# A change to a kernel

A Trainium2 kernel in Tile. Each change is traced through the code before it is run; then its result is given, and at the end why.

## The inputs

The reference program's inputs, by name, type and shape:

~~~text
x: float32 [1250, 512]
src: int32 [41250]
dst: int32 [41250]
L0_gnn_W1: float32 [512, 1024]
L0_gnn_att_src1: float32 [8, 128]
L0_gnn_att_dst1: float32 [8, 128]
L0_gnn_b1: float32 [1024]
L0_gnn_W2: float32 [1024, 512]
L0_gnn_att_src2: float32 [8, 64]
L0_gnn_att_dst2: float32 [8, 64]
L0_gnn_b2: float32 [512]
L1_gnn_Wq: float32 [2, 512, 512]
L1_gnn_bq: float32 [2, 512]
L1_gnn_Wk: float32 [2, 512, 512]
L1_gnn_Wv: float32 [2, 512, 512]
L1_gnn_Wo: float32 [2, 512, 512]
L1_gnn_bo: float32 [2, 512]
L1_gnn_W1: float32 [2, 256, 512]
L1_gnn_b1: float32 [2, 256]
L1_gnn_W2: float32 [2, 512, 256]
L1_gnn_b2: float32 [2, 512]
L1_gnn_g1: float32 [2, 512]
L1_gnn_beta1: float32 [2, 512]
L1_gnn_g2: float32 [2, 512]
L1_gnn_beta2: float32 [2, 512]
L1_gnn_ln_g: float32 [512]
L1_gnn_ln_b: float32 [512]
~~~

## The kernel

This version passes the check below. Parts that the changes do not touch are left out, as marked.

~~~python
import math
from contextlib import ExitStack
import concourse.bass as bass
import concourse.tile as tile
from concourse import mybir
from concourse._compat import with_exitstack
from concourse.masks import make_identity
F32 = mybir.dt.float32
F32R = mybir.dt.float32r
BF = mybir.dt.bfloat16
FP16 = mybir.dt.float16
I32 = mybir.dt.int32
AF = mybir.ActivationFunctionType
OP = mybir.AluOpType
AX = mybir.AxisListType
PSUM = bass.MemoryType.PSUM
DRAM = bass.MemoryType.DRAM
N = 1250
P = 125
NT = 10
D = 512
E = 41250
H = 8
NCK = 323
BIG = 1e30
PCS = ((0, 512), (512, 1024), (1024, 1250))
W = 25
NW = N // W
B = 5
SL = N // B
def band(k):
    lo, hi = [], []
    for n in (k * W, (k + 1) * W):
        p = n / N
        m, sd = 33.0 * n, math.sqrt(40000.0 * p * (1 - p))
        lo.append(m - 4.5 * sd - 4)
        hi.append(m + 4.5 * sd + 4)
    return max(0, int(lo[0] // 128)), min(NCK, int(-(-hi[1] // 128)))
def dap(t, off, ap):
    return bass.AP(tensor=t.tensor, offset=t.offset + off, ap=ap)
class Engines:
    def __init__(self, tc):
        self.tc = tc
        self.pin = False
        self.vector, self.scalar, self.tensor = (self.Queue(self, e) for e in (tc.nc.vector, tc.nc.scalar, tc.nc.tensor))
    class Queue:
        def __init__(self, owner, engine):
            self.owner, self.engine = owner, engine
        def __getattr__(self, name):
            f = getattr(self.engine, name)
            def call(*a, **k):
                i = f(*a, **k)
                if self.owner.pin:
                    self.owner.tc.keep_in_program_order(i)
                return i
            return call
@with_exitstack
def gnn(ctx: ExitStack, tc: tile.TileContext, x, xT, esrc, edst, W1, W1T, A1b, b1r, W2, W2T, A2b, b2r,
        WqT, WkT, WvT, WoT, F1T, F2T, vec, lnr, out):
    nc = tc.nc
    def sb(name, side=None):
        kw = {} if side is None else {"side": side}
        return tc.tile_pool(name=name, bufs=1, reuse_waits="tile", **kw)
    def psp(name):
        return tc.tile_pool(name=name, bufs=1, space=PSUM, reuse_waits="tile")
    eng = Engines(tc)
    const = ctx.enter_context(tc.tile_pool(name="const", bufs=1))
    dram = ctx.enter_context(tc.tile_pool(name="dram", bufs=1, space=DRAM))
    Cd = dram.tile([N * N], F32, name="Cd")
    Ld = dram.tile([N * N], F32, name="Ld")
    ad = [dram.tile([16 * N], F32, name=f"ad{i}") for i in range(2)]
    x1d = dram.tile([N, D], F32, name="x1d")
    xtd = dram.tile([4, 128, N], F32, name="xtd")
    Dd = dram.tile([NT * P * P], F32, name="Dd")
    qkd = [[dram.tile([4, 128, N], F32, name=f"{n}{i}") for n in ("qh", "ql", "kh", "kl")] for i in range(2)]
    eng.scalar.preload_act_table_set("natural_log_exp_and_others")
    ident = const.tile([128, 128], F32, name="ident")
    make_identity(nc, ident)
    identr = const.tile([128, 128], F32R, name="identr")
    eng.vector.tensor_copy(identr, ident)
    ones = const.tile([128, 1], F32, name="ones")
    eng.vector.memset(ones, 1.0)
    eps18 = const.tile([128, 1], F32, name="eps18")
    eng.vector.memset(eps18, 1e-18)
    eps5 = const.tile([128, 1], F32, name="eps5")
    eng.vector.memset(eps5, 1e-5)
    big = const.tile([128, 1], F32, name="big")
    eng.vector.memset(big, BIG)
    sel = const.tile([2, 128], F32, name="sel")
    selr = const.tile([2, 128], F32, name="selr")
    nc.gpsimd.iota(selr.rearrange("p (a b) -> p a b", a=2), pattern=[[1, 2], [0, 64]], base=0,
                   channel_multiplier=-1, allow_small_or_imprecise_dtypes=True)
    eng.vector.tensor_scalar(sel, selr, 0.0, None, op0=OP.is_equal)
    vecs = const.tile([128, vec.shape[1]], F32, name="vecs")
    def vcol(name, l, m):
        o = {"bq": 0, "bo": 8, "f2": 16, "g1": 24, "e1": 32, "g2": 40, "e2": 48, "f1": 56}[name]
        w = 2 if name == "f1" else 4
        return vecs[:, o + l * w + m:o + l * w + m + 1]
    def split(hi, lo, src, scale=None, pin=None):
        a = eng.scalar.activation(hi, src, AF.Copy, scale=1.0 if scale is None else scale)
        if scale is None:
            b = eng.vector.tensor_tensor(lo, src, hi.bitcast(F32), op=OP.subtract)
        else:
            b = eng.vector.scalar_tensor_tensor(lo, src, scale, hi.bitcast(F32), op0=OP.mult, op1=OP.subtract)
        if pin is not None:
            pin(a)
            pin(b)
    def mm3(ps, pairs, first=True, last=True):
        n = len(pairs)
        for i, (a, b) in enumerate(pairs):
            for q, (u, v) in enumerate(((0, 0), (0, 1), (1, 0))):
                eng.tensor.matmul(ps, a[u], b[v], start=first and i == 0 and q == 0,
                                 stop=last and i == n - 1 and q == 2)
    def load_w(pool, stage, dram_ap, kc, n, name, scale=None, bufs=4, aug=None):
        na = n + (0 if aug is None else aug.shape[-1])
        hi = pool.tile([128, kc, na], F32R, name=name + "_hi")
        lo = pool.tile([128, kc, na], F32R, name=name + "_lo")
        for k in range(kc):
            raw = stage.tile([128, n], F32, name=name + "_raw", tag="stage", bufs=bufs)
            nc.sync.dma_start(raw, dram_ap[k * 128:(k + 1) * 128, :])
            split(hi[:, k, 0:n], lo[:, k, 0:n], raw, scale)
            if aug is not None:
                split(hi[:, k, n:], lo[:, k, n:], aug[:, k, :])
        return hi, lo
    def rowcopy(dst, t, n):
        eng.vector.tensor_copy(dst, t[:16, :n, :P])
    def a_rows(acol, arow, adram, tile_of):
        for g in range(3):
            n = min(4, NT - 4 * g)
            t = tile_of()
            for j in range(n):
                eng.tensor.transpose(t[:16, j, :P], acol[:, 4 * g + j, :], ident[:P, :P])
            eng.scalar.activation(arow[:, 500 * g:500 * g + P * n].rearrange("p (a b) -> p a b", b=P), t[:16, :n, :P], AF.Copy)
        nc.sync.dma_start(adram.rearrange("(a b) -> a b", a=16), arow)
    def bcast_row(ab, adram, h, q=nc.sync):
        q.dma_start(ab[:, h, :], dap(adram, h * N, [[0, P], [1, N]]))
    def combine(pool, tag, bufs, ps, A, WT, kc, cc, dst):
        ab_ = pool.tile([128, cc, 16], F32, name=f"ab_{kc}")
        nc.sync.dma_start(ab_, A.rearrange("(c p) a -> p c a", p=128))
        for c in range(cc):
            wt = pool.tile([128, N], F32, name="wt", tag=tag, bufs=bufs)[:, 0:kc * 128]
            nc.sync.dma_start(wt, WT[c * 128:(c + 1) * 128, :])
            for k in range(kc):
                eng.tensor.matmul(ps[:, k, :], wt[:, k * 128:(k + 1) * 128], ab_[:, c, :],
                                 start=(k == 0 and c == 0), stop=(c == cc - 1), skip_group_check=True)
        eng.scalar.activation(dst, ps, AF.Copy)
    hx_pool = sb("hx", "right")
    hxp = hx_pool.__enter__()
    hext = hxp.tile([P, NT, 1024], F32, name="hext")
    acol = hxp.tile([P, NT, 16], F32, name="acol")
    cp_pool = sb("cp", "right")
    cp = cp_pool.__enter__()
    def counts(j):
        cr = cp.tile([P, N], F32, name="cr", bufs=2)
        nc.sync.dma_start(cr, dap(Cd, j * P * N, [[N, P], [1, N]]))
        return cr
    def neg_log(dst, src, tmp):
        eng.scalar.activation(tmp, src, AF.Ln, bias=eps18[:P])
        eng.scalar.activation(dst, src, AF.Identity, scale=-2 * BIG, bias=big[:P])
        eng.vector.scalar_tensor_tensor(dst, tmp, -1.0, dst, op0=OP.mult, op1=OP.max)
    def prep(j, cr, ln):
        lo, hi = j * P, (j + 1) * P
        cb = cp.tile([P, 3, P], F32, name="cb", bufs=1)
        first = eng.vector.tensor_copy(cb[:, 0], cr[:, lo:hi])
        if j == 1:
            tc.keep_in_program_order(first)
        eng.vector.tensor_tensor(cr[:, lo:hi], cr[:, lo:hi], ident[:P, :P], op=OP.add)
        neg_log(cr, cr, ln)
        neg_log(cb[:, 1], cb[:, 0], cb[:, 2])
        o = j * P * N
        if lo:
            nc.sync.dma_start(dap(Ld, o, [[N, P], [1, lo]]), cr[:, 0:lo])
        if hi < N:
            nc.sync.dma_start(dap(Ld, o + hi, [[N, P], [1, N - hi]]), cr[:, hi:])
        nc.sync.dma_start(dap(Ld, o + lo, [[N, P], [1, P]]), cb[:, 1])
        nc.sync.dma_start(dap(Dd, j * P * P, [[P, P], [1, P]]), cr[:, lo:hi])
        return cr
    with sb("px", "right") as px, sb("pa") as pa, psp("pspa") as pp:
        ei = pa.tile([128, 2, NCK], I32, name="ei")
        nc.sync.dma_start(ei[:, 0], esrc)
        nc.sync.dma_start(ei[:, 1], edst)
        ef = pa.tile([128, 2, NCK], F32, name="ef")
        eng.vector.tensor_copy(ef, ei)
        hi5 = pa.tile([128, NCK], F32, name="hi5")
# ... lines 185 to 187 left out
        lo5 = pa.tile([128, NCK], F32, name="lo5")
        eng.vector.scalar_tensor_tensor(lo5, hi5, -float(SL), ef[:, 0], op0=OP.mult, op1=OP.add)
        nlo5 = pa.tile([128, NCK], F32, name="nlo5")
        eng.vector.tensor_scalar(nlo5, lo5, -1.0, None, op0=OP.mult)
        key = pa.tile([128, NCK], F32, name="key")
        eng.vector.scalar_tensor_tensor(key, ef[:, 1], float(B), hi5, op0=OP.mult, op1=OP.add)
        io_i = pa.tile([128, SL], I32, name="io_i")
        nc.gpsimd.iota(io_i, pattern=[[1, SL]], base=0, channel_multiplier=0)
        io = pa.tile([128, SL], FP16, name="io")
        eng.vector.tensor_copy(io, io_i)
        iw = pa.tile([128, 128, 18], FP16, name="iw")
        eng.vector.tensor_copy(iw, io[:, 0:128, None].to_broadcast([128, 128, 18]))
        nc.sync.dma_start(vecs, vec)
        csum = pa.tile([P, NW // 2], F32, name="csum")
        Ls = {}
        def win(k, ps):
            c0, c1 = band(k)
            n = c1 - c0
            kr = pa.tile([128, 18], FP16, name="kr", bufs=3)
            eng.vector.tensor_scalar(kr[:, :n], key[:, c0:c1], -float(P * k), None, op0=OP.add)
            K = pa.tile([128, 128, n], BF, name="K", bufs=3)
            eng.vector.tensor_tensor(K, iw[:, :, :n], kr[:, None, :n].to_broadcast([128, 128, n]), op=OP.is_equal)
            for c in range(c0, c1):
                if c not in Ls:
                    Ls[c] = pa.tile([128, SL], BF, name="L", bufs=22)
                    if c % 3 == 2:
                        la = pa.tile([128, SL], FP16, name="la", bufs=3)
# ... lines 215 to 219 left out
        def windows(k0, k1):
            for kk in range(k0, k1):
                ps = pp.tile([128, 2, SL], F32, name="cps", bufs=2)
                for u in range(2):
                    win(2 * kk + u, ps[:, u, :])
                ps = ps[:P]
                ct = pa.tile([P, 2, SL], F32, name="ct", bufs=3)
                eng.scalar.activation(ct, ps, AF.Copy, accum_out=csum[:, kk:kk + 1])
                nc.sync.dma_start(dap(Cd, 2 * kk * P * SL, [[SL, P], [P * SL, 2], [1, SL]]), ct)
        def raw_tile():
            return pa.tile([128, N], F32, name="raw", bufs=3)
        raw = raw_tile()
        windows(0, 2)
        A1s = pa.tile([128, 4, 16], F32, name="A1s")
        combine(pa, "raw", 3, pp.tile([128, 4, 16], F32, name="A1p"), A1b, W1T, 4, 8, A1s)
        xh = px.tile([128, 4, N], F32R, name="xh")
        xl = px.tile([128, 4, N], F32R, name="xl")
# ... lines 237 to 240 left out
        W1h = px.tile([128, 4, 1040], F32R, name="W1h")
        W1l = px.tile([128, 4, 1040], F32R, name="W1l")
# ... lines 243 to 247 left out
        arow = pa.tile([16, N], F32, name="arow")
        for c0, c1 in PCS:
            ps = pp.tile([128, 512], F32, name="pp", bufs=4)
# ... lines 251 to 254 left out
        def proj1(i):
            s = slice(i * P, (i + 1) * P)
            for c0, c1 in ((0, 352), (352, 704), (704, 1040)):
                ps = pp.tile([P, 512], F32, name="pp", bufs=4)
                pv = ps[:, :c1 - c0]
                mm3(pv, [((xh[:, k, s], xl[:, k, s]), (W1h[:, k, c0:c1], W1l[:, k, c0:c1])) for k in range(4)])
                b = 16 if c0 == 0 else 0
                if b:
                    eng.scalar.activation(acol[:, i, :], pv[:, 0:16], AF.Copy)
                eng.scalar.activation(hext[:, i, c0 + b - 16:c1 - 16], pv[:, b:], AF.Copy)
        EARLY = 3
# ... lines 266 to 269 left out
        csr = pa.tile([P, 1], F32, name="csr")
        eng.vector.tensor_reduce(csr, csum, axis=AX.X, op=OP.add)
        cst = pp.tile([1, 1], F32, name="cst", tag="A1p")
        eng.tensor.matmul(cst, csr, ones[:P, :], start=True, stop=True)
        bad_f = pa.tile([1, 1], F32, name="bad_f")
        eng.vector.tensor_scalar(bad_f, cst, float(E), None, op0=OP.not_equal)
        bad = pa.tile([1, 1], I32, name="bad")
        eng.vector.tensor_copy(bad, bad_f)
        rv = nc.values_load(bad[0:1, 0:1], min_val=0, max_val=1)
        with tc.If(rv > 0):
            kw = pa.tile([128, NCK], F32, name="kw")
            eng.vector.tensor_copy(kw, key)
            with tc.For_i(0, NW, 1) as k:
                ps = pp.tile([P, SL], F32, name="fps", tag="cps", bufs=2)
                for c in range(NCK):
                    L = pa.tile([128, SL], BF, name="L", bufs=22)
                    eng.vector.tensor_scalar(L, io, lo5[:, c:c + 1], None, op0=OP.is_equal)
                    K = pa.tile([128, P], BF, name="Kf", tag="K", bufs=3)
                    eng.vector.tensor_scalar(K, io[:, :P], kw[:, c:c + 1], None, op0=OP.is_equal)
                    eng.tensor.matmul(ps, K, L, start=(c == 0), stop=(c == NCK - 1))
                ct = pa.tile([P, SL], F32, name="fct", tag="ct", bufs=3)
# ... lines 291 to 293 left out
        for i in range(EARLY, NT):
            if i == EARLY:
                cr = counts(0)
            if i == EARLY + 2:
                L0 = prep(0, cr, cp.tile([P, N], F32, name="cr", bufs=2))
            proj1(i)
    class Gat:
        def __init__(self, pool, psum, ab, acol):
            self.p, self.pp, self.ab, self.acol = pool, psum, ab, acol
            self.bias = {}
            self.nb = pool.tile([P, NT, 2, H], F32, name="nb")
        def prepare(self, j=None):
            js = slice(0, NT) if j is None else slice(j, j + 1)
            for v, sc in enumerate((-1.0, -0.8)):
                i = eng.vector.tensor_scalar(self.nb[:, js, v], self.acol[:, js, H:2 * H], sc, None, op0=OP.mult)
                if j:
                    tc.keep_in_program_order(i)
        def logits(self, j, heads, Lt):
            O, am = self.masked(j, heads, Lt)
            bs, steps = self.shift(j, heads, am)
            for f in steps:
                f()
            return O, bs
        def masked(self, j, heads, Lt):
            n = len(heads)
            am = self.p.tile([P, n], F32, name="am", bufs=3)
            O = {}
            for u, h in enumerate(heads):
                O[h] = self.p.tile([P, N], F32, name="O", bufs=self.nO)
                eng.vector.tensor_tensor_reduce(out=O[h], in0=self.ab[:, h, :], in1=Lt, scale=1.25, scalar=-3e38,
                                               op0=OP.subtract, op1=OP.max, accum_out=am[:, u:u + 1])
            return O, am
        def shift(self, j, heads, am):
            n, h0 = len(heads), heads[0]
            bs = self.p.tile([P, n], F32, name="bs", bufs=3)
            tt = self.p.tile([P, n], F32, name="tt", bufs=2)
            return bs, [lambda: eng.vector.scalar_tensor_tensor(tt, am, -0.8, self.nb[:, j, 1, h0:h0 + n],
                                                                op0=OP.mult, op1=OP.add),
                        lambda: eng.vector.scalar_tensor_tensor(bs, am, -0.16, tt, op0=OP.mult, op1=OP.min)]
        def probs(self, j, h, O, bias, den):
            self.mix(j, h, O)
            self.exp(O, bias, den)
        def mix(self, j, h, O):
            eng.vector.scalar_tensor_tensor(O, self.ab[:, h, :], self.nb[:, j, 0, h:h + 1], O, op0=OP.min, op1=OP.subtract)
        def exp(self, O, bias, den):
            eng.scalar.activation(O, O, AF.Exp, scale=-0.8, bias=bias, accum_out=den)
    def transpose_p(pp, src, dst, engines=("a", "a")):
        transposed_out(transposed(pp, src), dst, engines)
    def transposed(pp, src):
        ts = []
        for b, (i0, i1) in enumerate(((0, 8), (8, 10))):
            t = pp.tile([P, 2, 512] if b == 0 else [P, 1, 512], F32, name="ptA" if b == 0 else "ptB",
                        bufs=transpose_p.bufs[b])
            for i in range(i0, i1):
                u = i - i0
                eng.tensor.transpose(t[:, u // 4, (u % 4) * P:(u % 4 + 1) * P], src[:, i * P:(i + 1) * P], ident[:P, :P])
            ts.append((t, i0, i1))
        return ts
    def transposed_out(ts, dst, engines=("a", "a")):
        for b, (t, i0, i1) in enumerate(ts):
            n = min(4, i1 - i0)
            sv = t[:, :, 0:n * P].rearrange("p a (b c) -> p a b c", c=P)
            dv = dst(i0, i1).rearrange("p (a b) c -> p a b c", b=n)
            if engines[b] == "a":
                eng.scalar.activation(dv, sv, AF.Copy)
            else:
                eng.vector.tensor_copy(dv, sv)
    h2_pool = sb("h2")
    h2p = h2_pool.__enter__()
    hext2 = h2p.tile([P, NT, D], F32, name="hext2")
    acol2 = h2p.tile([P, NT, 16], F32, name="acol2")
    with sb("g1") as gp, psp("psg1") as pp:
        ab1 = gp.tile([P, H, N], F32, name="ab1")
        G = Gat(gp, pp, ab1, acol)
        G.nO = 4
        transpose_p.bufs = (2, 1)
        st = {}
        def weights():
            b1t = st["b1t"] = gp.tile([P, 1024], F32, name="b1t")
            b2t = st["b2t"] = gp.tile([P, D], F32, name="b2t")
            nc.sync.dma_start(b1t, dap(b1r, 0, [[0, P], [1, 1024]]))
            nc.sync.dma_start(b2t, dap(b2r, 0, [[0, P], [1, D]]))
            A2s = gp.tile([128, 8, 16], F32, name="A2s")
            ab_ = gp.tile([128, 4, 16], F32, name="ab_")
            nc.sync.dma_start(ab_, A2b.rearrange("(c p) a -> p c a", p=128))
            ps = pp.tile([128, 8, 16], F32, name="A2p", tag="pj", bufs=1)
            W2h = gp.tile([128, 8, 528], F32R, name="W2h")
            W2l = gp.tile([128, 8, 528], F32R, name="W2l")
            st["W2"] = (W2h, W2l)
            def comb(c):
                wt = gp.tile([128, 1024], F32, name="wt", bufs=2)
                nc.sync.dma_start(wt, W2T[c * 128:(c + 1) * 128, :])
                for k in range(8):
                    eng.tensor.matmul(ps[:, k, :], wt[:, k * 128:(k + 1) * 128], ab_[:, c, :],
                                     start=(k == 0 and c == 0), stop=(c == 3), skip_group_check=True)
                if c == 3:
                    eng.scalar.activation(A2s, ps, AF.Copy)
                    split(W2h[:, :, D:], W2l[:, :, D:], A2s)
            def load(k):
                raw = gp.tile([128, 1024], F32, name="wt", bufs=2)[:, 0:D]
                nc.sync.dma_start(raw, W2[k * 128:(k + 1) * 128, :])
                split(W2h[:, k, 0:D], W2l[:, k, 0:D], raw)
            return [lambda c=c: comb(c) for c in range(4)] + [lambda k=k: load(k) for k in range(8)]
        def proj2(j, hh, hl, hf):
            W2h, W2l = st["W2"]
            c0, c1 = 264 * hf, 264 * hf + 264
            ps = pp.tile([P, 512], F32, name="pj", bufs=1)
            pv = ps[:, :c1 - c0]
            mm3(pv, [((hh[:, k, :], hl[:, k, :]), (W2h[:, k, c0:c1], W2l[:, k, c0:c1])) for k in range(8)])
            e1 = min(c1, D)
            eng.vector.tensor_tensor(hext2[:, j, c0:e1], pv[:, :e1 - c0], st["b2t"][:, c0:e1], op=OP.add)
            if c1 > D:
                eng.scalar.activation(acol2[:, j, :], pv[:, D - c0:], AF.Copy)
        def probs(n):
            j, h = divmod(n, 8)
# ... lines 409 to 418 left out
            if h == 4 and j + 1 < NT:
                st["Ln"] = prep(j + 1, st.pop("cr"), gp.tile([P, N], F32, name="ln", bufs=1))
            if h % 2 == 0:
                st["O"], st["bs"] = G.logits(j, [h, h + 1], st["L"])
                st["den", n // 2] = gp.tile([P, 2], F32, name="den", bufs=4)
            O = st["O"][h]
# ... lines 425 to 427 left out
        def tr(n):
            PT = gp.tile([P, NT, P], F32, name="PT", bufs=2)
            transpose_p(pp, st.pop(("P", n)), lambda a, b_: PT[:, a:b_, :])
            st["PT", n] = PT
        fill = []
        def pv(n):
            j, h = divmod(n, 8)
            PT = st.pop(("PT", n))
            if h % 4 == 0:
                st["acc"] = pp.tile([P, 512], F32, name="acc", bufs=1)
                st["y"] = gp.tile([P, 512], F32, name="y", bufs=1)
            acc, y = st["acc"], st["y"]
            o = (h % 4) * 128
            for i in range(NT):
                eng.tensor.matmul(acc[:, o:o + 128], PT[:, i, :], hext[:, i, h * 128:(h + 1) * 128],
                                 start=(i == 0), stop=(i == NT - 1), skip_group_check=True)
            if h % 2:
                den = st.pop(("den", n // 2))
# ... lines 446 to 448 left out
                eng.vector.tensor_tensor(y[:, o:o + 256].rearrange("p (a b) -> p a b", a=2),
                                        acc[:, o:o + 256].rearrange("p (a b) -> p a b", a=2),
                                        den[:, :, None].to_broadcast([P, 2, 128]), op=OP.mult)
                hb = 512 * (h // 4) + o
                eng.vector.tensor_tensor(y[:, o:o + 256], y[:, o:o + 256], st["b1t"][:, hb:hb + 256], op=OP.add)
            if h == 3:
                st["hl", j] = (gp.tile([128, 8, P], F32R, name="hh", bufs=1), gp.tile([128, 8, P], F32R, name="hl", bufs=1))
            if h % 4 == 3:
                fill.append(lambda: hidden(j, h // 4, y))
            if h == 7:
                fill.append(lambda: proj2(j, *st["hl", j], 0))
                fill.append(lambda: proj2(j, *st.pop(("hl", j)), 1))
        def hidden(j, q, y):
            hh, hl = st["hl", j]
            t = pp.tile([128, 4, P], F32, name="yt", bufs=1)
            for u in range(4):
                eng.tensor.transpose(t[:, u, :], y[:, u * 128:(u + 1) * 128], ident[:P, :P])
            k = slice(4 * q, 4 * q + 4)
            eng.scalar.activation(hh[:, k, :], t, AF.Relu)
            eng.vector.scalar_tensor_tensor(hl[:, k, :], t, 0.0, hh[:, k, :].bitcast(F32), op0=OP.max, op1=OP.subtract)
        U = 8 * NT
        for n in range(U + 3):
            if n < 2:
                with tc.high_priority():
                    probs(n)
            elif n < U:
                probs(n)
            if n == 3:
# ... lines 477 to 486 left out
        arow2 = gp.tile([16, N], F32, name="arow2", tag="ln", bufs=1)
        a_rows(acol2, arow2, ad[1], lambda: pp.tile([128, 4, 128], F32, name="psT", tag="yt", bufs=1))
    cp_pool.__exit__(None, None, None)
    hx_pool.__exit__(None, None, None)
    def rstd(pool, dst, var, n):
        np_ = var.shape[0]
        t = pool.tile([128, n], F32, name="rs_t", bufs=2)[:np_]
        y = pool.tile([128, n], F32, name="rs_y", bufs=2)[:np_]
        eng.scalar.activation(t, var, AF.Ln, bias=eps5[:np_])
        eng.scalar.activation(y, t, AF.Exp, scale=-0.5)
        eng.vector.scalar_tensor_tensor(t, var, 1e-5, y, op0=OP.add, op1=OP.mult)
        eng.vector.scalar_tensor_tensor(t, t, -0.5, y, op0=OP.mult, op1=OP.mult)
        eng.vector.scalar_tensor_tensor(dst, t, 1.5, y, op0=OP.add, op1=OP.mult)
    def stats(pool, src, dst):
        n = src.shape[-1]
        w = {512: 512, 1250: 250}[n]
        st_ = pool.tile([128, n // w, 6], F32, name="bst", bufs=2)[:src.shape[0]]
        for i in range(n // w):
            eng.vector.bn_stats(st_[:, i, :], src[:, i * w:(i + 1) * w])
        eng.vector.bn_aggr(dst, st_.rearrange("p a b -> p (a b)"))
    ahp = ctx.enter_context(sb("ahp", "right"))
    ah = ahp.tile([128, 4, N], F32R, name="ah")
    al = ahp.tile([128, 4, N], F32R, name="al")
    w0_pool = sb("w0", "right")
    w0 = w0_pool.__enter__()
    bqn = const.tile([128, 8], F32, name="bqn")
    eng.vector.tensor_scalar(bqn, vecs[:, 0:8], -0.125, None, op0=OP.mult)
    def qk_evac(pool, l, isq, m, c0, c1, ps):
        qh, ql, kh, kl = qkd[l]
        w = 512 if l else 2 * P
        th = pool.tile([128, w], F32R, name="th", bufs=4)[:, :c1 - c0]
        tl = pool.tile([128, w], F32R, name="tl", bufs=4)[:, :c1 - c0]
        bq = bqn[:, 4 * l + m:4 * l + m + 1]
        def hi():
            if isq:
                eng.scalar.activation(th, ps, AF.Identity, bias=bq)
            else:
                eng.scalar.activation(th, ps, AF.Copy)
            nc.sync.dma_start((qh if isq else kh)[m][:, c0:c1], th.bitcast(F32))
        def lo():
            if isq:
                eng.vector.scalar_tensor_tensor(tl, ps, bq, th.bitcast(F32), op0=OP.add, op1=OP.subtract)
            else:
                eng.vector.tensor_tensor(tl, ps, th.bitcast(F32), op=OP.subtract)
            nc.sync.dma_start((ql if isq else kl)[m][:, c0:c1], tl.bitcast(F32))
        return hi, lo
    with sb("g2") as gp, psp("psg2") as pp:
        ab2 = gp.tile([P, H, N], F32, name="ab2")
        G = Gat(gp, pp, ab2, acol2)
        G.nO = 4
        transpose_p.bufs = (2, 1)
        st = {}
        at_unit = {}
        def later(d, kind, f):
            at_unit.setdefault((st["n"] + d, kind), []).append(f)
        def load_l(j):
            Lt = gp.tile([P, N], F32, name="Lt", bufs=2)
            nc.sync.dma_start(Lt, dap(Ld, j * P * N, [[N, P], [1, N]]))
            nc.sync.dma_start(Lt[:, j * P:(j + 1) * P], dap(Dd, j * P * P, [[P, P], [1, P]]))
            return Lt
        def masked(b):
            j, m = divmod(b, 4)
            if b == 0:
                st["Ln"] = load_l(0)
                for h in range(H):
                    bcast_row(ab2, ad[1], h)
            if m == 0:
                st["L"] = st.pop("Ln")
                if j + 1 < NT:
                    st["Ln"] = load_l(j + 1)
                st["den", j] = gp.tile([P, H], F32, name="den", bufs=3)
            st["P", b], st["am"] = G.masked(j, [2 * m, 2 * m + 1], st["L"])
        def mix(b, u):
            h = 2 * (b % 4) + u
            G.mix(b // 4, h, st["P", b][h])
        def exp(b, u):
            h = 2 * (b % 4) + u
            G.exp(st["P", b][h], st["bs", b][:, u:u + 1], st["den", b // 4][:, h:h + 1])
        def tr(b):
            st.pop(("bs", b))
            Ps = st.pop(("P", b))
            PT = st["PT", b] = gp.tile([P, NT, 2, P], F32, name="PT", bufs=2)
            for u, h in enumerate(Ps):
                for i0, i1 in ((0, 4), (4, 8), (8, 10)):
                    t = pp.tile([P, 4, P], F32, name="pt", bufs=4)[:, 0:i1 - i0]
                    for i in range(i0, i1):
                        eng.tensor.transpose(t[:, i - i0], Ps[h][:, i * P:(i + 1) * P], ident[:P, :P])
                    eng.scalar.activation(PT[:, i0:i1, u], t, AF.Copy)
        def pv(b):
            j, m = divmod(b, 4)
            PT = st.pop(("PT", b))
            o = pp.tile([128, P], F32, name="o", bufs=1)
            for i in range(NT):
                for u in range(2):
                    c = (2 * m + u) * 64
                    eng.tensor.matmul(o[64 * u:64 * u + 64], hext2[:, i, c:c + 64], PT[:, i, u],
                                      start=(i == 0), stop=(i == NT - 1))
            ot = gp.tile([128, P], F32, name="ot", bufs=2)
            def turn_o():
                if m == 0:
                    st["nat", j] = pp.tile([P, D], F32, name="nat", bufs=1)
                eng.tensor.transpose(st["nat", j][:, 128 * m:128 * m + 128], ot, ident)
                if m == 3:
                    finish(j)
            later(1, "a", lambda: eng.scalar.activation(ot, o, AF.Copy))
            later(1, "t", turn_o)
        def finish(j):
            y = gp.tile([P, D], F32, name="y", bufs=2)
            sc = gp.tile([P, 8], F32, name="sc", bufs=2)
            xj = gp.tile([P, D], F32, name="xj", bufs=1)
            js = slice(j * P, (j + 1) * P)
            def norm_rows():
                nat = st.pop(("nat", j))
                rd = st.pop(("den", j))
                return [
                    lambda: eng.vector.tensor_scalar(rd, rd, 1e-16, None, op0=OP.add),
                    lambda: eng.vector.reciprocal(rd, rd),
                    lambda: eng.vector.tensor_tensor_reduce(
                        out=y.rearrange("p (a b) -> p a b", a=8), in0=nat.rearrange("p (a b) -> p a b", a=8),
                        in1=rd[:, :, None].to_broadcast([P, 8, 64]), scale=1.0, scalar=-3e38, op0=OP.mult, op1=OP.max,
                        accum_out=sc[:, 7:8]),
                    lambda: eng.vector.tensor_scalar(sc[:, 0:1], sc[:, 7:8], -1.0, None, op0=OP.mult)]
            def log_sum():
                ej = gp.tile([P, D], F32, name="ej", bufs=1)
                eng.scalar.activation(ej, y, AF.Exp, bias=sc[:, 0:1], accum_out=sc[:, 1:2])
                eng.scalar.activation(sc[:, 2:3], sc[:, 1:2], AF.Ln)
            def residual():
                return [
                    lambda: eng.vector.tensor_tensor(sc[:, 2:3], sc[:, 0:1], sc[:, 2:3], op=OP.subtract),
                    lambda: eng.vector.scalar_tensor_tensor(y, y, sc[:, 2:3], xj, op0=OP.add, op1=OP.add),
                    lambda: stats(gp, y, sc[:, 3:5])]
            def root():
                t = st["rs_t"] = gp.tile([P, 2], F32, name="rs_t", bufs=2)
                eng.scalar.activation(t[:, 0:1], sc[:, 4:5], AF.Ln, bias=eps5[:P])
                eng.scalar.activation(t[:, 1:2], t[:, 0:1], AF.Exp, scale=-0.5)
            def shift():
                t = st.pop("rs_t")
                def f(d, a, c, b, o):
                    return lambda: eng.vector.scalar_tensor_tensor(d, a, c, b, op0=o, op1=OP.mult)
                return [f(t[:, 0:1], sc[:, 4:5], 1e-5, t[:, 1:2], OP.add), f(t[:, 0:1], t[:, 0:1], -0.5, t[:, 1:2], OP.mult),
                        f(sc[:, 5:6], t[:, 0:1], 1.5, t[:, 1:2], OP.add), f(sc[:, 6:7], sc[:, 3:4], -1.0, sc[:, 5:6], OP.mult)]
            def scale():
                eng.scalar.activation(y, y, AF.Identity, scale=sc[:, 5:6], bias=sc[:, 6:7])
                nc.sync.dma_start(x1d[js, :], y)
            def turn():
                t = st["tT"] = pp.tile([128, 4, P], F32, name="tT", tag="pj", bufs=2)
                for m in range(4):
                    eng.tensor.transpose(t[:, m, :], y[:, m * 128:(m + 1) * 128], ident[:P, :P])
            def turned_hi():
                t = st["tT"]
                eng.scalar.activation(ah[:, :, js], t, AF.Copy)
                xs = gp.tile([128, 4, P], F32, name="xs", bufs=1)
                eng.scalar.activation(xs, t, AF.Copy)
                nc.sync.dma_start(xtd[:, :, js].rearrange("m p t -> p m t"), xs)
            def turned_lo():
                eng.vector.tensor_tensor(al[:, :, js], st.pop("tT"), ah[:, :, js].bitcast(F32), op=OP.subtract)
            nc.sync.dma_start(xj, x[js, :])
            later(1, "v*", norm_rows)
            later(2, "a", log_sum)
            later(2, "v*", residual)
            later(3, "a", root)
            later(3, "v*", shift)
            later(4, "a", scale)
            later(4, "t", turn)
            later(5, "a", turned_hi)
            later(5, "v", turned_lo)
            if j % 2:
                for q in range(8):
                    later(6 + q, "t", lambda q=q: proj("qk"[q % 2], q // 2, (j - 1) * P))
        W0 = {}
        def load_w0(nm, k):
            if nm not in W0:
                W0[nm] = [w0.tile([128, 4, D], F32R, name=f"w{nm}_{p}") for p in "hl"]
            wh, wl = W0[nm]
            sc = -0.125 if nm == "q" else 1.0
            raw = gp.tile([128, D], F32, name="raw", bufs=2)
            nc.sync.dma_start(raw, (WqT if nm == "q" else WkT)[0, k * 128:(k + 1) * 128, :])
            later(1, "a", lambda: eng.scalar.activation(wh[:, k], raw, AF.Copy, scale=sc))
            later(1, "v", lambda: eng.vector.scalar_tensor_tensor(wl[:, k], raw, sc, wh[:, k].bitcast(F32),
                                                                 op0=OP.mult, op1=OP.subtract))
        def proj(nm, m, c0):
            wh, wl = W0[nm]
            c1 = c0 + 2 * P
            drain = c1 == N
            ps = pp.tile([128, 512], F32, name="pj", tag="nat" if drain and st["d"] % 3 == 2 else "pj",
                         bufs=1 if drain and st["d"] % 3 == 2 else 2)[:, :c1 - c0]
            st["d"] += 1
            mm = slice(m * 128, (m + 1) * 128)
            mm3(ps, [((wh[:, k, mm], wl[:, k, mm]), (ah[:, k, c0:c1], al[:, k, c0:c1])) for k in range(4)])
            hi, lo = qk_evac(w0, 0, nm == "q", m, c0, c1, ps)
            later(1, "a", hi)
            later(1, "v", lo)
        U = 4 * NT
        st["d"] = 0
        for k in range(8):
            at_unit.setdefault((2 + k // 2, "p"), []).append(lambda k=k: load_w0("qk"[k // 4], k % 4))
        def run(kind):
            for f in at_unit.pop((st["n"], kind), ()):
                f()
        vq = []
        def spare(all=False):
            while vq:
                vq.pop(0)()
                if not all:
                    break
        eng.pin = True
        G.prepare()
        b = 0
        while b < U or at_unit:
# ... lines 696 to 701 left out
            if b < U:
# ... lines 703 to 710 left out
                mix(b, 1)
            spare(True)
            if 1 <= b < U + 1:
                tr(b - 1)
# ... lines 715 to 720 left out
            b += 1
        eng.pin = False
    h2_pool.__exit__(None, None, None)
    w0_pool.__exit__(None, None, None)
    vp = ctx.enter_context(sb("vp"))
    vt = vp.tile([P, NT, D], F32, name="vt")
    vp.tile([128, 192], F32, name="gap")
    sp = ctx.enter_context(sb("slots"))
    def slot(name):
        return sp.tile([128, 2 * N], F32R, name=name, tag="slot", bufs=6)
    def weight(dram_ap, kc, n, name, scale=None, pin=False):
        h_ = slot(name + "h")
        if kc * n > N:
            l_ = slot(name + "l")[:, 0:kc * n].rearrange("p (k n) -> p k n", k=kc)
        else:
            l_ = h_[:, N:N + kc * n].rearrange("p (k n) -> p k n", k=kc)
        h_ = h_[:, 0:kc * n].rearrange("p (k n) -> p k n", k=kc)
        w = 1024 // n
        def step(k):
            raw = sp.tile([128, 1024], F32, name="raw", bufs=3).rearrange("p (k n) -> p k n", k=w)
            nc.sync.dma_start(raw, dram_ap[k * 128:(k + w) * 128, :].rearrange("(k p) n -> p k n", p=128))
            split(h_[:, k:k + w], l_[:, k:k + w], raw, scale, tc.keep_in_program_order if pin else None)
        return (h_, l_), [lambda k=k: step(k) for k in range(0, kc, w)]
    def wqkv(l):
        W = {}
        steps = []
        for n, a, sc in (("q", WqT, -0.125), ("k", WkT, None), ("v", WvT, None)):
            W[n], s_ = weight(a[l], 4, 512, "w" + n, sc)
            steps.append(s_)
        return W, steps
    def dense(pp, w_, xs, groups, done, after=(), add=None):
        after = list(after)
        for grp in groups:
            pss = [pp.tile([128, 512], F32, name="pf", bufs=8) for _ in grp]
            for i, (k, xh, xl) in enumerate(xs):
                for (m, c), ps in zip(grp, pss):
                    c0, c1 = PCS[c]
                    mm = slice(m * 128, (m + 1) * 128)
                    mm3(ps[:, :c1 - c0], [((w_[0][:, k, mm], w_[1][:, k, mm]), (xh[:, c0:c1], xl[:, c0:c1]))],
                        first=(i == 0), last=(i == len(xs) - 1 and add is None))
            if add is not None:
                for r in range(2):
                    for (m, c), ps in zip(grp, pss):
                        c0, c1 = PCS[c]
                        eng.tensor.matmul(ps[:, :c1 - c0], identr, add[r][:, m, c0:c1], start=False, stop=(r == 1))
            for (m, c), ps in zip(grp, pss):
                c0, c1 = PCS[c]
# ... lines 768 to 772 left out
    def rows(*ms):
        return [(m, c) for m in ms for c in range(3)]
    def blocks(h_, l_, pos=lambda k: k, n=4):
        return [(k, h_[:, pos(k)], l_[:, pos(k)]) for k in range(n)]
    def bnorm(pool, y, l, gn, en, m):
        mv = pool.tile([128, 2], F32, name="bmv", bufs=2)
        stats(pool, y, mv)
        rs = pool.tile([128, 2], F32, name="brs", bufs=3)
        rstd(pool, rs[:, 0:1], mv[:, 1:2], 1)
        eng.vector.tensor_tensor(rs[:, 0:1], rs[:, 0:1], vcol(gn, l, m), op=OP.mult)
        eng.vector.scalar_tensor_tensor(rs[:, 1:2], mv[:, 0:1], -1.0, rs[:, 0:1], op0=OP.mult, op1=OP.mult)
        eng.vector.tensor_tensor(rs[:, 1:2], vcol(en, l, m), rs[:, 1:2], op=OP.add)
        return rs
    def qk_load(l, m):
        qh, ql, kh, kl = qkd[l]
        QS, KH, KL = (slot(n).rearrange("p (a b) -> p a b", a=2) for n in ("QS", "KH", "KL"))
        steps = []
        for h2 in range(2):
            rr = slice(64 * h2, 64 * h2 + 64)
            for dst, a, b in ((QS, qh, ql), (KH, kh, kh), (KL, kl, kl)):
                for half, src in enumerate((a, b)):
                    steps.append(lambda d=dst[64 * half:64 * half + 64, h2], s_=src[m, rr]:
                                 nc.sync.dma_start(d.bitcast(F32), s_))
        return (QS, KH, KL), steps
    def second(m):
        return (m + 2) % 4
    W = {}
    W["v"], steps = weight(WvT[0], 4, 512, "wv")
    for f in steps:
        f()
    pos = lambda k: k
    es = ExitStack()
    for l in range(2):
        with sb(f"pj{l}") as pj, psp(f"pspj{l}") as pp:
            for w_, isq in ((lambda: W["q"], True), (lambda: W["k"], False)) if l else ():
                def done(m, c0, c1, ps):
                    for f in qk_evac(pj, l, isq, m, c0, c1, ps):
                        f()
                grps = [rows(0, 1), rows(2), rows(3)] if isq else [rows(m) for m in range(4)]
                W["k" if isq else "v"], after = weight((WkT if isq else WvT)[l], 4, 512, "w", pin=True)
                dense(pp, w_(), blocks(ah, al, pos), grps, done, after)
            QK = {}
            QK[0], steps = qk_load(l, 0)
            for f in steps:
                f()
            for i in range(NT):
                ps = pp.tile([128, 512], F32, name="pf", bufs=8)[:P]
                s = slice(i * P, (i + 1) * P)
                mm3(ps, [((xh[:, s], xl[:, s]), (W["v"][0][:, k, :], W["v"][1][:, k, :])) for k, xh, xl in blocks(ah, al, pos)])
                eng.scalar.activation(vt[:, i, :], ps, AF.Copy)
        with sb(f"at{l}") as at, psp(f"psat{l}") as pp:
            transpose_p.bufs = (1, 1)
            st = {}
            fill = []
            FF = {}
            U = 4 * NT * 2
            def qk(n):
# ... lines 830 to 846 left out
                if v == 0:
                    st["s", n // 4] = (at.tile([P, 2, 2], F32, name="mn", bufs=3), at.tile([P, 2, 2], F32, name="sm", bufs=4))
                if hh == 0:
                    lc = at.tile([P, N], F32, name="lc", bufs=2)
                    nc.sync.dma_start(lc, dap(Ld, j * P * N, [[N, P], [1, N]]))
                    st["lc"] = lc
                QS, KH, KL = st["qk"]
                mn, sm = st["s", n // 4]
                S = pp.tile([P, 3, 512], F32, name="S", bufs=1)
                for r2, Kx in enumerate((KH, KL)):
                    for b, (c0, c1) in enumerate(PCS):
                        eng.tensor.matmul(S[:, b, :c1 - c0], QS[:, hh, j * P:(j + 1) * P], Kx[:, hh, c0:c1],
                                         start=(r2 == 0), stop=(r2 == 1))
                w = at.tile([P, N], F32, name="w", bufs=4)
                Sf = S.rearrange("p a b -> p (a b)")[:, :N]
                eng.vector.tensor_tensor_reduce(out=w, in0=Sf, in1=st["lc"], scale=1.0, scalar=3e38, op0=OP.add,
                                               op1=OP.min, accum_out=mn[:, jj, hh:hh + 1])
                eng.scalar.activation(w, w, AF.Exp, scale=-1.0, bias=mn[:, jj, hh:hh + 1],
                                     accum_out=sm[:, jj, hh:hh + 1])
                st["w", n] = w
            def tr(n):
                v = n % 4
                jj, hh = divmod(v, 2)
                if v == 0:
                    st["PT", n // 4] = at.tile([P, NT, 2, 2, P], F32, name="PT", bufs=2)
                PT = st["PT", n // 4]
                transpose_p(pp, st.pop(("w", n)), lambda a, b_: PT[:, a:b_, hh, jj, :], ("a", "d") if n % 2 else ("d", "a"))
            def pv(n):
                G_, v = divmod(n, 4)
                m, g = divmod(G_, 5)
                PT = st["PT", G_]
                if v == 0:
                    st["o"] = pp.tile([128, 512], F32, name="o", bufs=1)
                o = st["o"]
                i0, i1 = (0, 3, 5, 8, 10)[v:v + 2]
                for i in range(i0, i1):
                    for hh in range(2):
                        c = (2 * m + hh) * 64
                        eng.tensor.matmul(o[64 * hh:64 * hh + 64, 0:250], vt[:, i, c:c + 64],
                                         PT[:, i, hh].rearrange("p a b -> p (a b)"),
                                         start=(i == 0), stop=(i == NT - 1))
# ... lines 888 to 892 left out
                elif v == 1:
                    rt = st["rt"] = pp.tile([128, 512], F32, name="rt", bufs=1)
                    for jj in range(2):
                        eng.tensor.transpose(rt[:2, jj * P:(jj + 1) * P], st["rc"][:, jj, :], ident[:P, :P])
                    st["rr"] = at.tile([2, 250], F32, name="rr", bufs=2)
                    eng.scalar.activation(st["rr"], rt[:2, 0:250], AF.Copy)
                elif v == 2:
                    rt = st["rt"]
                    eng.tensor.matmul(rt[:, 256:506], sel, st["rr"], start=True, stop=True)
                    st["rb"] = at.tile([128, 250], F32, name="rb", bufs=2)
                    eng.scalar.activation(st["rb"], rt[:, 256:506], AF.Copy)
                else:
                    st.pop(("PT", G_))
                    rb = st["rb"]
                    eng.vector.tensor_tensor(rb, o[:, 0:250], rb, op=OP.mult)
                    gs = slice(250 * g, 250 * g + 250)
                    eng.scalar.activation(ah[:, m, gs], rb, AF.Copy)
                    eng.vector.tensor_tensor(al[:, m, gs], rb, ah[:, m, gs].bitcast(F32), op=OP.subtract)
            for n in range(U + 6):
                if 2 <= n < U + 2:
# ... lines 913 to 918 left out
        with sb(f"ff{l}") as fp, psp(f"psff{l}") as pp:
            xt = xtp.tile([128, 4, N], F32, name="xt")
            for m in range(4):
                nc.sync.dma_start(xt[:, m], xtd[m])
            bh = fp.tile([128, 4, N], F32R, name="bh")
            bl = fp.tile([128, 4, N], F32R, name="bl")
# ... lines 925 to 933 left out
            def stage1(bn, gn, en, norm):
                def done(m, c0, c1, ps):
                    if norm is norm2:
                        eng.scalar.activation(xt[:, m, c0:c1], ps, AF.Identity, bias=vcol(bn, l, m))
                    else:
                        eng.vector.scalar_tensor_tensor(xt[:, m, c0:c1], ps, vcol(bn, l, m), xt[:, m, c0:c1], op0=OP.add, op1=OP.add)
                    if c1 == N:
                        fin = norm(*pend.pop(0)) if pend else None
                        pend.append((m, bnorm(fp, xt[:, m], l, gn, en, m)))
                        if fin:
                            fin()
                return done
            def flush(norm):
                while pend:
                    norm(*pend.pop(0))()
            def norm1(m, rs):
                pin(eng.scalar.activation(bh[:, m], xt[:, m], AF.Identity, scale=rs[:, 0:1], bias=rs[:, 1:2]))
                pin(eng.scalar.activation(xt[:, m], xt[:, m], AF.Identity, scale=rs[:, 0:1], bias=rs[:, 1:2]))
                return lambda: pin(eng.vector.tensor_tensor(bl[:, m], xt[:, m], bh[:, m].bitcast(F32), op=OP.subtract))
            def norm2(m, rs):
                q = second(m)
                if l == 0:
                    pin(eng.scalar.activation(ah[:, q], xt[:, m], AF.Identity, scale=rs[:, 0:1], bias=rs[:, 1:2]))
                pin(eng.scalar.activation(xt[:, m], xt[:, m], AF.Identity, scale=rs[:, 0:1], bias=rs[:, 1:2]))
                def fin():
                    if l == 0:
                        pin(eng.vector.tensor_tensor(al[:, q], xt[:, m], ah[:, q].bitcast(F32), op=OP.subtract))
                        nc.sync.dma_start(xtd[m], xt[:, m])
                return fin
            def relu(m, c0, c1, ps):
                f = fp.tile([128, 512], F32, name="f", bufs=3)[:, :c1 - c0]
                eng.scalar.activation(ah[:, m, c0:c1], ps, AF.Relu, bias=vcol("f1", l, m))
                eng.scalar.activation(f, ps, AF.Relu, bias=vcol("f1", l, m))
                eng.vector.tensor_tensor(al[:, m, c0:c1], f, ah[:, m, c0:c1].bitcast(F32), op=OP.subtract)
# ... lines 968 to 974 left out
    with sb("pz") as pz, psp("pspz") as pp:
        lg = pz.tile([P, 2, D], F32, name="lg")
        nc.sync.dma_start(lg, dap(lnr, 0, [[0, P], [D, 2], [1, D]]))
        y = pz.tile([P, NT, D], F32, name="y")
        mv = pz.tile([P, NT, 2], F32, name="mv")
        rs = pz.tile([P, NT], F32, name="rs")
        mv2 = pz.tile([P, NT, 2], F32, name="mv2")
        rs2 = pz.tile([P, NT], F32, name="rs2")
        for g in range(2):
            J = range(5 * g, 5 * g + 5)
            js = slice(5 * g, 5 * g + 5)
            for j in J:
                t = pp.tile([P, D], F32, name="tz", bufs=3)
# ... lines 988 to 992 left out
            for j in J:
                xj = pz.tile([P, D], F32, name="xj", bufs=3)
# ... lines 995 to 1004 left out
def _layout(i):
    import numpy as np
    def c(a):
        return np.ascontiguousarray(a)
# ... lines 1009 to 1014 left out
    for li, w in ((1, 128), (2, 64)):
        Wn = i[f"L0_gnn_W{li}"]
        A = np.zeros((H * w, 16), Wn.dtype)
# ... lines 1018 to 1027 left out
_ORDER = ["x", "xT", "esrc", "edst", "W1", "W1T", "A1b", "b1r", "W2", "W2T", "A2b", "b2r",
          "WqT", "WkT", "WvT", "WoT", "F1T", "F2T", "vec", "lnr"]
def _build(arrays):
    import numpy as np
    import concourse.bacc as bacc
    nc = bacc.Bacc("TRN2", target_bir_lowering=False, num_devices=1)
    args = [nc.dram_tensor(f"in_{n}_dram", arrays[n].shape, mybir.dt.from_np(arrays[n].dtype),
                           kind="ExternalInput").ap() for n in _ORDER]
    args.append(nc.dram_tensor("out_0_dram", (N, D), mybir.dt.from_np(np.dtype("float32")),
                               kind="ExternalOutput").ap())
    with tile.TileContext(nc) as tc:
        gnn(tc, *args)
    return nc
def kernel(**inputs):
    from concourse.bass_utils import run_bass_kernel_spmd
    arrays = _layout(inputs)
    nc = _build(arrays)
    r = run_bass_kernel_spmd(nc, [{f"in_{n}_dram": arrays[n] for n in _ORDER}], core_ids=[0])
    return r.results[0]["out_0_dram"]
~~~

## The check

Each version is built for the chip and then run in the instruction-level simulator with its race detector on. The run must end, and the outputs must be finite and agree with the reference within bounds. A version can fail by a data race, a semaphore race, a deadlock, NaN or inf, wrong values, a read of memory that it has not written, or a refusal by the build. The simulator fills memory that was never written with NaN and refuses most reads of bytes that still belong to an earlier tile. Tile gives a tile its slot at its first write; tiles of one tag take their slots in the order in which the code first writes them, while other ready work may be reordered; a deadlock over slots is found when the kernel is built. The race detector takes semaphore waits and drains, with what follows from them, as order. Queue order serves between TensorE's matmuls and transposes, except in the row-tile case below; on another engine it does not order a compute instruction's write after an earlier compute instruction's read, whatever the distance. It also counts as data races, when nothing orders them, two engines on one PSUM bank and 32-partition quadrant, reads included; two matmuls from different row tiles of one tiling mode into one bank and quadrant; and two Pool instructions in which different Q7 cores both read or both write the same 16 partitions, the cores being counted from each operand's start partition. A wait on an engine's compute instruction covers its earlier compute instructions. Most reads of SBUF or PSUM bytes last written under another tensor's name are refused, padding included.

## Change 1, to the kernel above

~~~diff
--- before.py
+++ after.py
@@ -78,6 +78,8 @@
     make_identity(nc, ident)
     identr = const.tile([128, 128], F32R, name="identr")
     eng.vector.tensor_copy(identr, ident)
+    nidentr = const.tile([128, 128], F32R, name="nidentr")
+    eng.vector.tensor_scalar(nidentr, ident, -1.0, None, op0=OP.mult)
     ones = const.tile([128, 1], F32, name="ones")
     eng.vector.memset(ones, 1.0)
     eps18 = const.tile([128, 1], F32, name="eps18")
@@ -523,13 +525,20 @@
             else:
                 eng.scalar.activation(th, ps, AF.Copy)
             nc.sync.dma_start((qh if isq else kh)[m][:, c0:c1], th.bitcast(F32))
-        def lo():
-            if isq:
+        def rest():
+            eng.tensor.matmul(ps, nidentr, th, start=False, stop=True)
+        def lo(on_act=False):
+            if on_act:
+                if isq:
+                    eng.scalar.activation(tl, ps, AF.Identity, bias=bq)
+                else:
+                    eng.scalar.activation(tl, ps, AF.Copy)
+            elif isq:
                 eng.vector.scalar_tensor_tensor(tl, ps, bq, th.bitcast(F32), op0=OP.add, op1=OP.subtract)
             else:
                 eng.vector.tensor_tensor(tl, ps, th.bitcast(F32), op=OP.subtract)
             nc.sync.dma_start((ql if isq else kl)[m][:, c0:c1], tl.bitcast(F32))
-        return hi, lo
+        return hi, lo, rest
     with sb("g2") as gp, psp("psg2") as pp:
         ab2 = gp.tile([P, H, N], F32, name="ab2")
         G = Gat(gp, pp, ab2, acol2)
@@ -672,10 +681,15 @@
                          bufs=1 if drain and st["d"] % 3 == 2 else 2)[:, :c1 - c0]
             st["d"] += 1
             mm = slice(m * 128, (m + 1) * 128)
-            mm3(ps, [((wh[:, k, mm], wl[:, k, mm]), (ah[:, k, c0:c1], al[:, k, c0:c1])) for k in range(4)])
-            hi, lo = qk_evac(w0, 0, nm == "q", m, c0, c1, ps)
+            mm3(ps, [((wh[:, k, mm], wl[:, k, mm]), (ah[:, k, c0:c1], al[:, k, c0:c1])) for k in range(4)],
+                last=not (not drain))
+            hi, lo, rest = qk_evac(w0, 0, nm == "q", m, c0, c1, ps)
             later(1, "a", hi)
-            later(1, "v", lo)
+            if not drain:
+                later(1, "t", rest)
+                later(2, "a", lambda: lo(True))
+            else:
+                later(1, "v", lo)
         U = 4 * NT
         st["d"] = 0
         for k in range(8):
@@ -806,7 +820,7 @@
         with sb(f"pj{l}") as pj, psp(f"pspj{l}") as pp:
             for w_, isq in ((lambda: W["q"], True), (lambda: W["k"], False)) if l else ():
                 def done(m, c0, c1, ps):
-                    for f in qk_evac(pj, l, isq, m, c0, c1, ps):
+                    for f in qk_evac(pj, l, isq, m, c0, c1, ps)[:2]:
                         f()
                 grps = [rows(0, 1), rows(2), rows(3)] if isq else [rows(m) for m in range(4)]
                 W["k" if isq else "v"], after = weight((WkT if isq else WvT)[l], 4, 512, "w", pin=True)
~~~

### Trace

1. The diff, hunk by hunk.
 - Hunk 1: adds the const tile `nidentr`, [128,128] F32R, 512 bytes per partition, written by VectorE from `ident`.
 - Hunk 2: `qk_evac` gains `rest`, a matmul of `nidentr` and `th` into `ps` with `start=False, stop=True`. `lo` gains an `on_act` path on ScalarE, and three closures are returned.
 - Hunk 3: `proj` leaves its group without `stop` when not `drain`. `rest` goes to `later(1, "t", ...)` and `lo(True)` to `later(2, "a", ...)`. This touches PSUM tag `pj` (bufs 2) and SBUF tags `th` and `tl` (bufs 4).
 - Hunk 4: the layer 1 caller takes `[:2]`.

2. Hunk 1: are the bytes there before the first read? `make_identity(nc, ident)` fills `ident`, then `eng.vector.tensor_scalar(nidentr, ident, -1.0, None, op0=OP.mult)` writes the whole tile, long before section g2. The input is F32 in SBUF, the output F32R in SBUF. No trouble there.

3. Hunk 2: is the arithmetic right? For k, `th` is the F32R rounding of `ps`, and `rest` adds -th, so `ps` holds the remainder and the Copy gives tl = ps - th. For q, th = round(ps + bq); afterwards ps holds S - th, and Identity with `bias=bq` gives S - th + bq, which is what the old subtraction gave. The stationary operand is a negated identity, symmetric, so the transposition is harmless. Shapes: `nidentr` is 128x128, `th` is [128, 250], `ps` is [128, 250]. K is 128, so no row tiles arise. Values agree.

4. Does the accumulation bit survive between `mm3` and `rest`? The first matmul of `mm3` has `start=True`, the others do not, and `rest` has `start=False`. By the Trainium skill's PSUM page, a matmul without the first flag adds where the bit is set, the last flag has no observable effect on trn2, and a synchronised read of a partial sum inside a group is allowed. Each `ps` tile has its own bank, [128, 512] F32 being 2 KiB, so no other group's start clears the bits. ScalarE's read by `hi` leaves them alone. Nothing wrong in the numbers.

5. `last=not (not drain)` equals `last=drain`. For j = 9, c0 = 1000 and c1 = 1250 = N, so `drain` is true and the old path stays. For j = 1, 3, 5, 7 the new path runs, with c0 = 0, 250, 500, 750.

6. Does `rest` read `th` before `hi` writes it? Both sit in the unit after `proj`: `hi` under "a", `rest` under "t". The order of `run("a")` and `run("t")` is in omitted lines. The printed pair `later(1, "a", lambda: ... activation(ot, o ...))` and `later(1, "t", turn_o)`, where `turn_o` transposes `ot`, shows that "a" precedes "t" in a unit, since otherwise `ot` would be read unwritten. That closes the question.

7. Now the slots of tag `pj`. Its users are `proj` (`ps`) and `turn` (`tT`, `tag="pj", bufs=2`). Let finish(1) run at unit n. It appends `later(4, "t", turn)`, then for q in 0..7 `later(6 + q, "t", proj)`. So `proj` q runs at n+6+q. `pv` handles one b per unit, so finish(2) comes at n+4, and its `turn` lands at n+8 under "t".

8. By hand, first trips:
 - n+4: turn(1) takes one slot; its readers, `turned_hi` and `turned_lo`, run at n+5.
 - n+6 "t": proj 0 takes slot A, and appends `rest` 0 to (n+7, "t") and `lo` 0 to (n+8, "a").
 - n+7 "t": the list is proj 1, then rest 0. proj 1 takes slot B and appends rest 1 to (n+8, "t") and lo 1 to (n+9, "a").
 - n+8 "a": lo 0 reads slot A after rest 0; A is then free. hi 1 reads B.
 - n+8 "t": the list order is the append order. proj 2 came at unit n, turn(2) at n+4, rest 1 at n+7. So proj 2, turn(2), rest 1.

9. At n+8, proj 2 takes A, waiting for lo 0, which is satisfiable. turn(2) then needs a slot of `pj`. A belongs to proj 2, whose last accessors are rest 2 (n+9) and lo 2 (n+10). B belongs to proj 1, whose remaining accessors are rest 1, next in this very list, and lo 1 at n+9. Does something free a slot without those? A release depends on all accessors of the tile, and `rest` 1 writes B, so no.

10. Could `rest` 1 be scheduled ahead of the transposes of turn(2)? `eng.pin = True` is set before `G.prepare()` and cleared after the loop. `Queue.__getattr__` calls `keep_in_program_order` on every instruction issued through `eng.tensor`, so the TensorE order is turn(2), then rest 1. The transpose waits for slot B or A; B waits for lo 1, lo 1 for rest 1, rest 1 for the transpose ahead of it on TensorE. A waits for rest 2, later still. That is a cycle.

11. Would another position in the list help? If turn(2) ran before proj 2, it would take A, and proj 2 would then need B, still ahead of rest 1. The cycle would be the same. In the version before, B's last readers were hi and lo on ScalarE and VectorE in unit n+8, depending on no later TensorE instruction, so the wait ended.

12. Remaining places. `th` has 4 buffers, and each is now held until its `rest`; with one `proj` per unit about two are live. `tl` is written one unit later on ScalarE and is likewise short-lived. Hunk 4: `[:2]` gives `hi` and `lo` with `on_act=False`, the old behaviour. `lambda: lo(True)` closes over the locals of its own `proj` call, so it is bound correctly. The drain's use of `nat` is unchanged.

13. Weighing: arithmetic, operands and read order hold. The one fault is the slot cycle at unit n+8 of the first pair, certain on every schedule, because the tag has two slots, three tiles are live, and the TensorE order is pinned. It would be found while the kernel is built. The forecast is a deadlock over the `pj` slots.

Verdict before the run: it deadlocks (chance of passing: 4 in 100).

### Result

The version deadlocked.

~~~text
DeadlockException: Deadlock detected!
Tile xj_9822 (needed by I-9823, InstDMACopy from kernel.py::652) is waiting for a slot of tag 'xj' (without tag= or offset=, a tile's tag is its name) of pool 'g2' (bufs=1); all of that tag's slots are held by xj_9422.
Tile Lt_9935 (needed by I-9936, InstDMACopy from kernel.py::553) is waiting for a slot of tag 'Lt' (without tag= or offset=, a tile's tag is its name) of pool 'g2' (bufs=2); all of that tag's slots are held by Lt_9138, Lt_9535.
Tile tT_9414 (needed by I-9415, InstMatmult from kernel.py::52) is waiting for a slot of tag 'pj' of pool 'psg2' (bufs=2); all of that tag's slots are held by pj_9307, pj_9399.
If the tiles on a line above must be live at the same time, raise bufs= for their tag or give some of them another tag.
  line 1058, in kernel: nc = _build(arrays)
  line 1052, in _build: with tile.TileContext(nc) as tc:
~~~

## Trying a fix

Steps 8 to 10 found it: tT_9414 is the tile of turn(2), and pj_9307 and pj_9399 are those of proj 1 and proj 2, filling bufs=2. The lines for xj_9822 and Lt_9935 name later tiles, stalled behind it. A third pj slot is needed.

~~~diff
--- before.py
+++ after.py
@@ -578,5 +578,5 @@
             for u, h in enumerate(Ps):
                 for i0, i1 in ((0, 4), (4, 8), (8, 10)):
-                    t = pp.tile([P, 4, P], F32, name="pt", bufs=4)[:, 0:i1 - i0]
+                    t = pp.tile([P, 4, P], F32, name="pt", bufs=3)[:, 0:i1 - i0]
                     for i in range(i0, i1):
                         eng.tensor.transpose(t[:, i - i0], Ps[h][:, i * P:(i + 1) * P], ident[:P, :P])
@@ -639,5 +639,5 @@
                 nc.sync.dma_start(x1d[js, :], y)
             def turn():
-                t = st["tT"] = pp.tile([128, 4, P], F32, name="tT", tag="pj", bufs=2)
+                t = st["tT"] = pp.tile([128, 4, P], F32, name="tT", tag="pj", bufs=3)
                 for m in range(4):
                     eng.tensor.transpose(t[:, m, :], y[:, m * 128:(m + 1) * 128], ident[:P, :P])
@@ -679,5 +679,5 @@
             drain = c1 == N
             ps = pp.tile([128, 512], F32, name="pj", tag="nat" if drain and st["d"] % 3 == 2 else "pj",
-                         bufs=1 if drain and st["d"] % 3 == 2 else 2)[:, :c1 - c0]
+                         bufs=1 if drain and st["d"] % 3 == 2 else 3)[:, :c1 - c0]
             st["d"] += 1
             mm = slice(m * 128, (m + 1) * 128)
~~~

At n+8 the live tiles are proj 1, proj 2 and turn(2), now three slots; at n+9 lo 1 frees one before proj 3. Banks stay at eight: pt 3, o 1, nat 1, pj 3. Each pt tile is copied out before the next is written in code order, so three cannot deadlock. What remains is whether the check accepts a read inside the group left open for rest, which the deadlock hid. A pass is likely. Chance of passing: 82 in 100.

The patched version stopped with an error in the simulator.

~~~text
RuntimeError: Attempt to read from psum tensor pj_9213 but that data is in the middle of an accumulation group. 
~~~

### A second try, on top of the first

The slot fault is gone: the build ended, and a fault that it hid now shows. pj_9213 was made before pj_9307, the tile of proj 1, so it is likely proj 0's. Change 1 passes last=not (not drain) to mm3, which is False for c0 = 0, so none of the twelve matmuls has stop. In the next unit hi reads ps, while the only stop is in rest, which comes after hi because it needs th. Step 4 judged that read by the chip; the simulator refuses it. This repair is to close the group before hi and still let rest add to the sum. The last flag clears no written-bit, so mm3 can stop, and rest, with start=False, still adds. skip_group_check=True, as combine uses it, admits that matmul outside an open group. No other printed call of mm3 leaves such a group open for a read.

~~~diff
--- before.py
+++ after.py
@@ -527,5 +527,5 @@
             nc.sync.dma_start((qh if isq else kh)[m][:, c0:c1], th.bitcast(F32))
         def rest():
-            eng.tensor.matmul(ps, nidentr, th, start=False, stop=True)
+            eng.tensor.matmul(ps, nidentr, th, start=False, stop=True, skip_group_check=True)
         def lo(on_act=False):
             if on_act:
@@ -683,5 +683,5 @@
             mm = slice(m * 128, (m + 1) * 128)
             mm3(ps, [((wh[:, k, mm], wl[:, k, mm]), (ah[:, k, c0:c1], al[:, k, c0:c1])) for k in range(4)],
-                last=not (not drain))
+                last=True)
             hi, lo, rest = qk_evac(w0, 0, nm == "q", m, c0, c1, ps)
             later(1, "a", hi)
~~~

hi now reads after the group's stop, so the refused read is gone. rest adds -th because the bits set by mm3 stay set: each proj tile has a bank to itself, and its slot is not reused before lo. The order hi, rest, lo and the three slots are unchanged. The remaining risk is how the simulator treats an addition after stop: if it overwrote, tl would be wrong. combine uses the same flag without a start on most of its regions, which speaks for a pass. Chance of passing: 88 in 100.

The patched version passed the check.

The run confirms that three `pj` slots, and `last=True` together with `skip_group_check=True`, pass the check, with values within bounds; neither of the last two was tested alone, and the patched version was not run on a chip. The patch cures both faults for the check; to the second only the checker objects. It gives up one `pt` buffer. A tag of its own for `tT`, with `bufs=1`, beside `pt` at three and `pj` at two would also make eight banks, untested. That the `xj` and `Lt` tiles stalled behind `tT`, and that `lo` 1 comes before proj 3, rests on the left-out loop.

## Why change 1 failed

Two rules decide. The first is Tile's: a slot is released only after all its tile's accessors, so a tile cannot get a slot whose release needs an instruction behind that tile's first write on a pinned engine, and at least one slot of the tag must be free of that. Before the change `hi` and `lo` needed no later TensorE instruction, and two slots were enough.

The second is the simulator's: where a group's matmuls carry no `skip_group_check=True`, as in `mm3`, it refuses a read inside a group that has not had its stop. Before the change `mm3` stopped the group ahead of `hi`. By the Trainium skill's PSUM page a chip allows such a read when it is synchronised, and the last flag has no observable effect on trn2, so there the flag changes nothing.

On a chip. The build stops while the instructions are being ordered, so no program exists and nothing reaches a chip.

The trace in hindsight. The forecast of a deadlock was right, and steps 8 to 10 decided it. Recounted, units n+4 to n+9, c0 of 0, 250, 500, 750 and 512 bytes hold.

Step 13, "The one fault is the slot cycle", is false: the deadlock hid a second one. Step 4 took the read in the middle of the group from the chip's rules, and the check is stricter.

Step 11, "The cycle would be the same", is unproven: with `turn` first, slot A would be released by `turned_hi` and `turned_lo`, and whether those stall depends on left-out lines. The order in step 8 does not need it. Step 8's list leaves out `turn_o`; its place beside rest 1 depends on left-out lines.

Step 6 inferred "a" before "t" from `ot`, not from the omitted loop. The deadlock did not test the arithmetic of steps 3 and 4; the patched version keeps it and passed.

To carry over. When a change gives a PSUM tile a later accessor on an engine held in program order, list that tag's live tiles unit by unit and check that each tile waiting for a slot has at least one whose release needs no instruction that sits behind that tile on that engine. Where that accessor is a matmul that adds to the tile's sum, and the group's matmuls before it carry no `skip_group_check=True`, the simulator also asks that the group is stopped before any read that comes ahead of it.
